# A change to a kernel

A Trainium2 kernel in raw Bass. Each change is traced through the code before it is run; then its result is given, and at the end why.

## The inputs

From the reference program:

~~~python
kernel_name = 'mk_gps_d1_gnn_r32_32dc75'
~~~

The reference program's inputs, by name, type and shape:

~~~text
x: float32 [96, 1024]
src: int32 [3072]
dst: int32 [3072]
edge_type_5: int32 [3072]
L0_gnn_edge_type_weights: float32 [4]
L0_gnn_wq: float32 [1024, 1024]
L0_gnn_bq: float32 [1024]
L0_gnn_wk: float32 [1024, 1024]
L0_gnn_bk: float32 [1024]
L0_gnn_wv: float32 [1024, 1024]
L0_gnn_bv: float32 [1024]
L0_gnn_wiq: float32 [1024, 1024]
L0_gnn_biq: float32 [1024]
L0_gnn_wik: float32 [1024, 1024]
L0_gnn_bik: float32 [1024]
L0_gnn_wiv: float32 [1024, 1024]
L0_gnn_biv: float32 [1024]
L0_gnn_wo: float32 [1024, 1024]
L0_gnn_bo: float32 [1024]
L0_mix_qkv_w: float32 [1024, 3072]
L0_mix_qkv_b: float32 [3072]
L0_mix_out_w: float32 [1024, 1024]
L0_mix_out_b: float32 [1024]
L0_mix_w1: float32 [1024, 128]
L0_mix_b1: float32 [128]
L0_mix_w2: float32 [128, 1024]
L0_mix_b2: float32 [1024]
L0_mix_g1: float32 [1024]
L0_mix_be1: float32 [1024]
L0_mix_g2: float32 [1024]
L0_mix_be2: float32 [1024]
L0_ffn_rhs: float32 [1024, 1024]
~~~

## The kernel

This version passes the check below. Parts that the changes do not touch are left out, as marked.

~~~python
from contextlib import ExitStack
import concourse.bass as bass
from concourse import mybir
F32 = mybir.dt.float32
BF16 = mybir.dt.bfloat16
I32 = mybir.dt.int32
ALU = mybir.AluOpType
ACT = mybir.ActivationFunctionType
AX = mybir.AxisListType
P = 128
N = 96
D = 1024
KT = D // P
H = 16
HD = D // H
E = 3072
EC = E // P
HALF = 512
TPB = KT // 2
LN_EPS = 1e-5
ATTN_EPS = 1e-6
ABSMAX_FLOOR = 1e-12
INT8_MAX = 127.0
ROUND = 1.5 * 2.0 ** 23
FAR = 1e30
DIGIT = 4
DIGIT0 = 80
ORDER = ["q", "mk", "mv", "mq", "k", "v", "q2", "ow", "k2", "v2", "w12", "wo"]
CHUNK = 2 * D
RING = 9
RHS_AFTER = 6
FIRST = {}
_n = 0
for _w in ORDER:
    FIRST[_w] = _n
    _n += 1 if _w == "w12" else 4
CHUNKS = _n
COLS = ["bq", "bk", "bv", "biq", "bik", "biv", "mqb", "mkb", "mvb", "outb", "g1", "be1", "g2", "be2"]
COL = {name: KT * i for i, name in enumerate(COLS)}
COL_B1 = KT * len(COLS)
NCOLS = COL_B1 + 1
def build(nc, x, weights, rhs, cols, rowbias, edge_cols, edge_rows, etw, out):
    assert CHUNKS % RING == 0
    with ExitStack() as ctx:
        sems = {}
        def ev(name):
            if name not in sems:
                sems[name] = ctx.enter_context(nc.semaphore(name))
            return sems[name]
        def sb(name, shape, dt=F32):
            return ctx.enter_context(nc.sbuf_tensor(name, shape, dt))
        ring = sb("ring", [P, RING, CHUNK])
        rhs_stage = sb("rhs_stage", [P, 2, CHUNK])
        rhs_q = sb("rhs_q", [P, 4, CHUNK], BF16)
        x_rows = sb("x_rows", [N, D])
        xn_rows = sb("xn_rows", [N, D])
        ln_rows = sb("ln_rows", [N, D])
        base_rows = sb("base_rows", [N, D])
        xnT = sb("xnT", [P, KT, N])
        lnT = sb("lnT", [P, KT, N])
        qT = sb("qT", [P, KT, N])
        kT = sb("kT", [P, KT, N])
        vT = sb("vT", [P, KT, N])
        mqT = sb("mqT", [P, KT, N])
        mkT = sb("mkT", [P, KT, N])
        mvT = sb("mvT", [P, KT, N])
        negT = sb("negT", [P, KT, N])
        expT = sb("expT", [P, KT, N])
        kf_rows = sb("kf_rows", [N, D])
        mv_rows = sb("mv_rows", [N, D])
        kvz = sb("kvz", [P, 2, KT, P])
        yT = sb("yT", [P, KT, N])
        late = sb("late", [P, E // 2 + EC * N // 2])
        cols_sb = sb("cols_sb", [P, NCOLS])
        rowb = sb("rowb", [2, D])
        hT = sb("hT", [P, N])
        ident = sb("ident", [P, P])
        identb = sb("identb", [P, P], BF16)
        upper = sb("upper", [P, P])
        blockm = sb("blockm", [P, P])
# ... lines 81 to 89 left out
        code = sb("code", [P, EC])
        is0 = sb("is0", [P, EC])
        junk = sb("junk", [P, P])
        dst_val = sb("dst_val", [P, EC, N], BF16)
        etw_sb = sb("etw_sb", [N, 4])
        sp_a = sb("sp_a", [N, 4])
        sp_b = sb("sp_b", [N, 4])
# ... lines 97 to 117 left out
        q8T = sb("q8T", [P, KT, N], BF16)
        eps = sb("eps", [N, 1])
        warm = sb("warm", [N, 1])
        y1T, owT = xnT, expT
        q2T, k2T, aT = mqT, mkT, vT
        y1_rows = kf_rows
        ln2_rows, ln2T = mv_rows, lnT
        probs = kvz[:, :, :, :].rearrange("p a b c -> p (a b c)")[0:N, 0:H * N].rearrange("p (h n) -> p h n", h=H)
        x1_rows, xl_rows = xn_rows, ln_rows
        q_rows = mv_rows[:, 0:D // 2].bitcast(BF16)
        probsT = late[0:N, 0:H * N].rearrange("p (h n) -> p h n", h=H)
        v2_rows = late[0:N, H * N:H * N + D]
        keyrow = late[0:2, 0:E // 2].bitcast(BF16)
        src_hot = late[:, E // 2:E // 2 + EC * N // 2].bitcast(BF16).rearrange("p (c n) -> p c n", c=EC)
        edge_row_i = rhs_q[:, :, :].rearrange("p a b -> p (a b)")[0:2, 0:2 * E].bitcast(I32)
        bank = [ctx.enter_context(nc.psum_tensor(f"bank{i}", [P, HALF], F32)) for i in range(8)]
        def slot(w, q):
            return ring[:, (FIRST[w] + q) % RING, :]
        def chunk_count(w, q):
            return FIRST[w] + q + 1
        def tiles(b):
            return bank[b][:, 0:TPB * N].rearrange("p (j n) -> p j n", j=TPB)
        def col(name, j0, j1):
            return cols_sb[:, COL[name] + j0:COL[name] + j1]
        def spread(ap, n):
            return ap.unsqueeze(2).to_broadcast([ap.shape[0], ap.shape[1], n])
        def group_heads(g):
            return range(8 * (g // 2) + g % 2, 8 * (g // 2) + 8, 2)
        block = ctx.enter_context(nc.Block())
        @block.sync
        def _(sp):
            sp.dma_start(x_rows[:, :], x).then_inc(ev("x_loaded"), 16)
            sp.dma_start(rowb[:, :], rowbias).then_inc(ev("rowb_loaded"), 16)
            for s in range(RING):
                sp.dma_start(ring[:, s, :], weights[s]).then_inc(ev(f"slot_full{s}"), 16)
            with sp.Fori(1, CHUNKS // RING) as r:
                for s in range(RING):
                    sp.wait_ge(ev("chunk_done"), r * RING + (s + 1 - RING))
                    sp.dma_start(ring[:, s, :], weights[bass.ds(r * RING + s, 1)].rearrange("a p n -> (a p) n"))\
                        .then_inc(ev(f"slot_full{s}"), 16)
            for h in range(2):
                sp.wait_ge(ev("out_ready"), h + 1)
                sp.dma_start(out[:, h * HALF:(h + 1) * HALF], x1_rows[:, h * HALF:(h + 1) * HALF])\
                    .then_inc(ev("out_stored"), 16)
            sp.wait_ge(ev("out_stored"), 32)
        @block.gpsimd
        def _(pool):
# ... lines 165 to 174 left out
            pool.iota(node_iota[:, :], [[1, N]], base=0, channel_multiplier=0,
                      allow_small_or_imprecise_dtypes=True).then_inc(ev("node_iota"), 1)
            pool.iota(digit_exp[:, :], [[DIGIT, EC]], base=DIGIT0, channel_multiplier=0).then_inc(ev("digit_exp"), 1)
            pool.wait_ge(ev("edge_rows_loaded"), 16)
            pool.tensor_copy(keyrow, edge_row_i).then_inc(ev("keyrow"), 1)
            pool.wait_ge(ev("edge_cols_loaded"), 16)
            pool.tensor_copy(edge_f[:, :, :], edge_i[:, :, :]).then_inc(ev("edge_f"), 1)
            pool.wait_ge(ev("x_loaded"), 16)
            pool.wait_ge(ev("rowbias_out"), 2)
            pool.tensor_tensor(base_rows[:, :], x_rows[:, :], base_rows[:, :], ALU.add).then_inc(ev("base0"), 1)
            pool.wait_ge(ev("chunk_done"), RHS_AFTER)
            for c in range(2):
                pool.dma_start(rhs_stage[:, c, :], rhs[c]).then_inc(ev(f"rhs_full{c}"), 16)
            for c in range(4):
                pool.wait_ge(ev("rhs_pmax"), c + 1)
                pool.partition_all_reduce(ramax[:, c % 2, :], ramax[:, c % 2, :], P,
                                          bass.bass_isa.ReduceOp.max).then_inc(ev("rhs_amax"), 1)
                if c + 2 < 4:
                    pool.wait_ge(ev("rhs_rounded"), c + 1)
                    pool.dma_start(rhs_stage[:, c % 2, :], rhs[c + 2]).then_inc(ev(f"rhs_full{c % 2}"), 16)
            pool.wait_ge(ev("base0"), 1)
            pool.wait_ge(ev("y1_rows"), 2)
            pool.tensor_tensor(base_rows[:, :], base_rows[:, :], y1_rows[:, :], ALU.add).then_inc(ev("base"), 1)
        @block.scalar
        def _(act):
            A = nc.scalar
            act.dma_start(edge_row_i, edge_rows).then_inc(ev("edge_rows_loaded"), 16)
            act.dma_start(edge_i[:, :, :], edge_cols).then_inc(ev("edge_cols_loaded"), 16)
            act.dma_start(cols_sb[:, :], cols).then_inc(ev("cols_loaded"), 16)
            act.dma_start(etw_sb[:, :], etw).then_inc(ev("etw_loaded"), 16)
            def deviation(i):
                act.wait_ge(ev("ln_stats"), i + 1)
                A.activation(sd[:, i:i + 1], mv[:, i, 1:2], ACT.Sqrt, bias=eps[:, :]).then_inc(ev("ln_sd"), 1)
            def add_bias(banks, h, dst, bias, name):
                for j in range(TPB * h, TPB * h + TPB):
                    ins = A.activation(dst[:, j, :], tiles(banks[h])[:, j % TPB, :], ACT.Identity,
                                       bias=col(bias, j, j + 1))
                ins.then_inc(ev(name), 1)
            def drain_T(w, banks, dst, bias, name):
                for h in range(2):
                    act.wait_ge(ev("chunk_done"), chunk_count(w, 2 * h + 1))
                    add_bias(banks, h, dst, bias, name)
            def copy_rows(dst, banks, ready, name):
                for h in range(2):
                    act.wait_ge(ev(ready), h + 1)
                    A.activation(dst[:, h * HALF:(h + 1) * HALF], bank[banks[h]][0:N, :], ACT.Copy).then_inc(ev(name), 1)
            def round_rhs(c):
                act.wait_ge(ev("rhs_scaled"), c + 1)
                st = rhs_stage[:, c % 2, :]
                A.activation(st, st, ACT.Copy, bias=ROUND).then_inc(ev("rhs_magic"), 1)
                act.wait_ge(ev("rhs_magic"), c + 1)
                A.activation(rhs_q[:, c, :], st, ACT.Copy, bias=-ROUND).then_inc(ev("rhs_rounded"), 1)
            act.wait_ge(ev("eps_set"), 1)
            A.activation(warm[:, :], eps[:, :], ACT.Sqrt).then_inc(ev("warm"), 1)
            deviation(0)
            act.wait_ge(ev("xn_tr"), 2)
            A.activation(xnT[:, TPB:KT, :], tiles(1), ACT.Copy).then_inc(ev("xnT_b"), 1)
            deviation(1)
            copy_rows(base_rows, (6, 7), "rowbias_ps", "rowbias_out")
            act.wait_ge(ev("etw_loaded"), 16)
            A.activation(sp_a[:, :], etw_sb[:, :], ACT.Abs).then_inc(ev("etw_abs"), 1)
            act.wait_ge(ev("etw_abs"), 1)
# ... lines 237 to 241 left out
            drain_T("mk", (0, 1), mkT, "mkb", "mkT")
            act.wait_ge(ev("mk_neg"), 1)
            A.activation(expT[:, :, :], negT[:, :, :], ACT.Exp).then_inc(ev("mk_exp"), 1)
            drain_T("mv", (2, 3), mvT, "mvb", "mvT")
            copy_rows(kf_rows, (4, 5), "kf_tr", "kf_rows")
            copy_rows(mv_rows, (6, 7), "mv_tr", "mv_rows")
            drain_T("mq", (0, 1), mqT, "mqb", "mqT")
            act.wait_ge(ev("mq_neg"), 1)
            A.activation(expT[:, :, :], negT[:, :, :], ACT.Exp).then_inc(ev("mq_exp"), 1)
            round_rhs(0)
            drain_T("k", (2, 3), kT, "bk", "kT")
            round_rhs(1)
            drain_T("v", (0, 1), vT, "bv", "vT")
            round_rhs(2)
            drain_T("q2", (2, 3), q2T, "biq", "q2T")
            round_rhs(3)
            drain_T("ow", (0, 1), owT, "outb", "owT")
            copy_rows(y1_rows, (4, 5), "y1_tr", "y1_rows")
            deviation(2)
            drain_T("k2", (2, 3), k2T, "bik", "k2T")
            for g in range(4):
                act.wait_ge(ev("scores_shifted"), g + 1)
                hs = group_heads(g)
                pg = probs[:, hs[0]:hs[-1] + 1:2, :]
                A.activation(pg, pg, ACT.Exp).then_inc(ev("probs_exp"), 1)
            act.wait_ge(ev("h_ps"), 1)
            A.activation(hT[:, :], bank[2][:, 0:N], ACT.Gelu, bias=cols_sb[:, COL_B1:COL_B1 + 1]).then_inc(ev("hT"), 1)
            act.wait_ge(ev("hT"), 1)
            A.activation(warm[:, :], eps[:, :], ACT.Sqrt).then_inc(ev("warm"), 1)
            act.wait_ge(ev("chunk_done"), chunk_count("v2", 3))
            for h in range(2):
                A.activation(v2_rows[:, h * HALF:(h + 1) * HALF], bank[h][0:N, :], ACT.Copy).then_inc(ev("v2_rows"), 1)
            for h in range(2):
                act.wait_ge(ev("pv_ps"), h + 1)
                add_bias((0, 1), h, aT, "biv", "aT")
            deviation(3)
# ... lines 278 to 285 left out
        def _(dve):
            V = nc.vector
# ... lines 288 to 304 left out
            def affine_T(banks, dst, g, b, ps_ready, name):
                for h in range(2):
                    js = slice(TPB * h, TPB * (h + 1))
                    dve.wait_ge(ev(ps_ready), h + 1)
                    V.tensor_tensor(dst[:, js, :], tiles(banks[h]), spread(col(g, js.start, js.stop), N), ALU.mult)\
                        .then_inc(ev(name + "_g"), 1)
                    dve.wait_ge(ev(name + "_g"), h + 1)
                    V.tensor_tensor(dst[:, js, :], dst[:, js, :], spread(col(b, js.start, js.stop), N), ALU.add)\
                        .then_inc(ev(name), 1)
            def features(src, neg, exp, ready, name):
                dve.wait_ge(ev(ready), 2)
                V.tensor_scalar(neg[:, :, :], src[:, :, :], 0.0, None, ALU.min).then_inc(ev(name + "_neg"), 1)
                dve.wait_ge(ev(name + "_exp"), 1)
                V.scalar_tensor_tensor(src[:, :, :], src[:, :, :], 0.0, exp[:, :, :], ALU.max, ALU.add)\
                    .then_inc(ev(name + "_feat"), 1)
# ... lines 320 to 332 left out
            V.tensor_copy(xnT[:, 0:TPB, :], tiles(0)).then_inc(ev("xnT_a"), 1)
# ... lines 334 to 345 left out
            V.tensor_tensor(code[:, :], etype, is0[:, :], ALU.add).then_inc(ev("code"), 1)
            dve.wait_ge(ev("code"), 1)
            dve.wait_ge(ev("digit"), 1)
            V.tensor_tensor(code[:, :], code[:, :], digit[:, :].bitcast(F32), ALU.mult).then_inc(ev("code"), 1)
            dve.wait_ge(ev("cols_loaded"), 16)
            affine_T((4, 5), lnT, "g1", "be1", "lnx_tr", "lnT")
            dve.wait_ge(ev("node_iota"), 1)
            iota_c = node_iota[:, :].unsqueeze(1).to_broadcast([P, EC, N])
            V.tensor_tensor(src_hot, iota_c, spread(esrc, N), ALU.is_equal).then_inc(ev("src_hot"), 1)
            V.tensor_tensor(dst_val[:, :, :], iota_c, spread(edst, N), ALU.is_equal).then_inc(ev("dst_hot"), 1)
            dve.wait_ge(ev("upper"), 1)
            dve.wait_ge(ev("keyc"), 1)
            for c in range(EC):
# ... lines 359 to 363 left out
                V.scalar_tensor_tensor(junk[:, :], bank[b][:, (c % TPB) * P:(c % TPB + 1) * P], keyc[:, c:c + 1],
                                       upper[:, :], ALU.is_equal, ALU.mult, accum_out=dup[:, c:c + 1])\
                    .then_inc(ev("dup"), 1)
            dve.wait_ge(ev("dup"), EC)
            V.scalar_tensor_tensor(code[:, :], dup[:, :], 0.0, code[:, :], ALU.is_equal, ALU.mult).then_inc(ev("code"), 1)
            dve.wait_ge(ev("code"), 3)
            dve.wait_ge(ev("dst_hot"), 1)
            V.tensor_tensor(dst_val[:, :, :], dst_val[:, :, :], spread(code[:, :], N), ALU.mult).then_inc(ev("dst_val"), 1)
            dve.wait_ge(ev("etw_ln"), 1)
            V.scalar_tensor_tensor(wmask[:, :], etw_sb[:, :], 0.0, sp_a[:, :], ALU.max, ALU.add).then_inc(ev("wmask"), 1)
            features(mkT, negT, expT, "mkT", "mk")
            dve.wait_ge(ev("mk_feat"), 1)
# ... lines 376 to 404 left out
            def max_rhs(c):
                dve.wait_ge(ev(f"rhs_full{c % 2}"), 16 * (c // 2 + 1))
                V.tensor_reduce(ramax[:, c % 2, :], rhs_stage[:, c % 2, :].rearrange("p (k n) -> p n k", k=KT),
                                AX.X, ALU.max, apply_absolute_value=True).then_inc(ev("rhs_pmax"), 1)
            def scale_rhs(c):
                st = rhs_stage[:, c % 2, :].rearrange("p (k n) -> p k n", k=KT)
                dve.wait_ge(ev("rhs_amax"), c + 1)
                sc = rscale[:, c * 256:(c + 1) * 256]
                V.tensor_scalar(sc, ramax[:, c % 2, :], ABSMAX_FLOOR, 1.0 / INT8_MAX, ALU.max, ALU.mult)\
                    .then_inc(ev("rhs_scale"), 1)
                dve.wait_ge(ev("rhs_scale"), c + 1)
                V.reciprocal(rinv[:, c % 2, :], sc).then_inc(ev("rhs_inv"), 1)
                dve.wait_ge(ev("rhs_inv"), c + 1)
                V.tensor_tensor(st, st, rinv[:, c % 2, :].unsqueeze(1).to_broadcast([P, KT, 256]), ALU.mult)\
                    .then_inc(ev("rhs_div"), 1)
                dve.wait_ge(ev("rhs_div"), c + 1)
                V.tensor_scalar(st, st, INT8_MAX, -INT8_MAX, ALU.min, ALU.max).then_inc(ev("rhs_scaled"), 1)
            max_rhs(0)
            max_rhs(1)
            scale_rhs(0)
            features(mqT, negT, expT, "mqT", "mq")
            dve.wait_ge(ev("z_sb"), 1)
            dve.wait_ge(ev("blockm"), 2)
            V.tensor_tensor(kvz[:, 1, :, :], blockm[:, :].unsqueeze(1).to_broadcast([P, KT, P]),
                            spread(z_sb[:, :], P), ALU.mult).then_inc(ev("kv"), 1)
            for h in range(2):
                dve.wait_ge(ev("kv_ps"), h + 1)
                V.tensor_tensor(kvz[:, 0, TPB * h:TPB * (h + 1), :], bank[4 + h][:, :].rearrange("p (j n) -> p j n", j=TPB),
                                blockm[:, :].unsqueeze(1).to_broadcast([P, TPB, P]), ALU.mult).then_inc(ev("kv"), 1)
            scale_rhs(1)
            for h in range(2):
                js = slice(TPB * h, TPB * (h + 1))
                dve.wait_ge(ev("den_ps"), h + 1)
                V.tensor_scalar(negT[:, js, :], tiles(6 + h), ATTN_EPS, None, ALU.max).then_inc(ev("den"), 1)
            dve.wait_ge(ev("den"), 2)
            V.reciprocal(negT[:, :, :], negT[:, :, :]).then_inc(ev("rden"), 1)
            dve.wait_ge(ev("rden"), 1)
            for h in range(2):
                js = slice(TPB * h, TPB * (h + 1))
                V.tensor_tensor(yT[:, js, :], tiles(4 + h), negT[:, js, :], ALU.mult).then_inc(ev("yT"), 1)
            for c in (2, 3):
                max_rhs(c)
                scale_rhs(c)
            for h in range(2):
                js = slice(TPB * h, TPB * (h + 1))
                dve.wait_ge(ev("owT"), h + 1)
                V.tensor_tensor(y1T[:, js, :], xnT[:, js, :], owT[:, js, :], ALU.add).then_inc(ev("y1T"), 1)
            layer_norm(2, y1_rows[:, :], ln2_rows[:, :], "y1_rows", (1, 2))
            affine_T((2, 3), ln2T, "g2", "be2", "ln2_tr", "ln2T")
            dve.wait_ge(ev("mask"), 4)
            def shift_scores(g):
                hs = group_heads(g)
                pg = probs[:, hs[0]:hs[-1] + 1:2, :]
# ... lines 458 to 479 left out
                shift_scores(g)
                normalise(g - 1)
            normalise(3)
            for g in range(4):
                hs = group_heads(g)
                dve.wait_ge(ev("probs_tr"), g + 1)
                V.tensor_copy(probsT[:, hs[0]:hs[-1] + 1:2, :], tiles(4 + g)[0:N, :, :]).then_inc(ev("probsT"), 1)
            dve.wait_ge(ev("base"), 1)
            for h in range(2):
                cs = slice(h * HALF, (h + 1) * HALF)
                dve.wait_ge(ev("wo_ps"), h + 1)
                V.tensor_tensor(x1_rows[:, cs], bank[2 + h][0:N, :], base_rows[:, cs], ALU.add).then_inc(ev("x1"), 1)
# ... lines 492 to 528 left out
        def _(pe):
            T = nc.tensor
            def chunk_arrived(w, q):
                c = FIRST[w] + q
                pe.wait_ge(ev(f"slot_full{c % RING}"), 16 * (c // RING + 1))
            def project_T(w, src, banks, q):
                chunk_arrived(w, q)
                for j in (2 * q, 2 * q + 1):
                    for k in range(KT):
                        ins = T.matmul(tiles(banks[j // TPB])[:, j % TPB, :],
                                       slot(w, q)[:, ((j % 2) * KT + k) * P:((j % 2) * KT + k + 1) * P],
                                       src[:, k, :], start=(k == 0), stop=(k == KT - 1))
                ins.then_inc(ev("chunk_done"), 1)
            def rows_to_T(src, banks, name):
                for h in range(2):
                    for j in range(TPB * h, TPB * h + TPB):
                        ins = T.transpose(tiles(banks[h])[:, j % TPB, :], src[:, j * P:(j + 1) * P], ident[0:N, 0:N])
                    ins.then_inc(ev(name), 1)
            def T_to_rows(src, banks, name):
                for h in range(2):
                    for j in range(TPB * h, TPB * h + TPB):
                        ins = T.transpose(bank[banks[h]][0:N, (j % TPB) * P:(j % TPB + 1) * P], src[:, j, :], ident[:, :])
                    ins.then_inc(ev(name), 1)
            def keys(r):
                pe.wait_ge(ev("rowbias_out"), 2)
                if r:
                    pe.wait_ge(ev("dup"), 8 * r)
                for b in range(2):
                    o = (2 * r + b) * HALF
                    T.matmul(bank[6 + b][:, :], keyw[:, :], keyrow[:, o:o + HALF], start=True, stop=True)\
                        .then_inc(ev("keys_ps"), 1)
# ... lines 560 to 575 left out
            keys(0)
            project_T("q", xnT, (2, 3), 2)
            project_T("q", xnT, (2, 3), 3)
            pe.wait_ge(ev("lnT"), 2)
            project_T("mk", lnT, (0, 1), 0)
            keys(1)
            project_T("mk", lnT, (0, 1), 1)
            project_T("mk", lnT, (0, 1), 2)
            keys(2)
            project_T("mk", lnT, (0, 1), 3)
            pe.wait_ge(ev("qT"), 2)
            project_T("mv", lnT, (2, 3), 0)
            project_T("mv", lnT, (2, 3), 1)
# ... lines 589 to 603 left out
            T_to_rows(mvT, (6, 7), "mv_tr")
            project_T("mq", lnT, (0, 1), 2)
            project_T("mq", lnT, (0, 1), 3)
            project_T("k", xnT, (2, 3), 0)
            project_T("k", xnT, (2, 3), 1)
            pe.wait_ge(ev("kf_rows"), 2)
            pe.wait_ge(ev("mv_rows"), 2)
            for j in range(KT):
                js = slice(j * P, (j + 1) * P)
                ins = T.matmul(bank[4 + j // TPB][:, (j % TPB) * P:(j % TPB + 1) * P], kf_rows[:, js], mv_rows[:, js],
                               start=True, stop=True)
                if j % TPB == TPB - 1:
                    ins.then_inc(ev("kv_ps"), 1)
            project_T("k", xnT, (2, 3), 2)
            project_T("k", xnT, (2, 3), 3)
            pe.wait_ge(ev("mqT"), 2)
            project_T("v", xnT, (0, 1), 0)
            pe.wait_ge(ev("kv"), 3)
            pe.wait_ge(ev("mq_feat"), 1)
            for what in range(2):
                for j in range(KT):
                    ins = T.matmul(tiles(4 + 2 * what + j // TPB)[:, j % TPB, :], kvz[:, what, j, :], mqT[:, j, :],
                                   start=True, stop=True)
                    if what == 1 and j % TPB == TPB - 1:
                        ins.then_inc(ev("den_ps"), 1)
            for q in range(1, 4):
                project_T("v", xnT, (0, 1), q)
            pe.wait_ge(ev("kT"), 2)
            for q in range(4):
                project_T("q2", qT, (2, 3), q)
            pe.wait_ge(ev("vT"), 2)
            pe.wait_ge(ev("yT"), 2)
            for q in range(4):
                project_T("ow", yT, (0, 1), q)
            pe.wait_ge(ev("q2T"), 2)
            project_T("k2", kT, (2, 3), 0)
            pe.wait_ge(ev("y1T"), 2)
            T_to_rows(y1T, (4, 5), "y1_tr")
            for q in range(1, 4):
                project_T("k2", kT, (2, 3), q)
            def project_rows(w, src, banks, q, start):
                chunk_arrived(w, q)
                for k in (2 * q, 2 * q + 1):
                    for h in range(2):
                        ins = T.matmul(bank[banks[h]][0:N, :], src[:, k, :],
                                       slot(w, q)[:, (k % 2) * D + h * HALF:(k % 2) * D + (h + 1) * HALF],
                                       start=start and k == 0, stop=(k == KT - 1), skip_group_check=True)
                ins.then_inc(ev("chunk_done"), 1)
            pe.wait_ge(ev("owT"), 2)
            project_rows("v2", vT, (0, 1), 0, True)
            pe.wait_ge(ev("k2T"), 2)
            pe.wait_ge(ev("y1_rows"), 2)
            for g in range(4):
                for i, h in enumerate(group_heads(g)):
# ... lines 658 to 720 left out
def kernel(**inputs):
# ... lines 722 to 738 left out
    weights = np.ascontiguousarray(np.concatenate([parts[w] for w in ORDER]))
# ... lines 740 to 755 left out
    aps = [nc.dram_tensor(n, v.shape, mybir.dt.from_np(v.dtype), kind="ExternalInput").ap() for n, v in arrays.items()]
    out = nc.dram_tensor("out_rows", (N, D), F32, kind="ExternalOutput").ap()
# ... lines 758 to 761 left out
~~~

## The check

Each version is built for the chip and then run in the instruction-level simulator with its race detector on. The run must end, and the outputs must be finite and agree with the reference within bounds. A version can fail by a data race, a semaphore race, a deadlock, NaN or inf, wrong values, a read of memory that it has not written, or a refusal by the build. The simulator fills memory that was never written with NaN and refuses most reads of bytes that still belong to an earlier tile.

## Change 1, to the kernel above

~~~diff
--- before.py
+++ after.py
@@ -4,6 +4,7 @@
 F32 = mybir.dt.float32
 BF16 = mybir.dt.bfloat16
 I32 = mybir.dt.int32
+F32R = mybir.dt.float32r
 ALU = mybir.AluOpType
 ACT = mybir.ActivationFunctionType
 AX = mybir.AxisListType
@@ -27,20 +28,24 @@
 DIGIT0 = 80
 ORDER = ["q", "mk", "mv", "mq", "k", "v", "q2", "ow", "k2", "v2", "w12", "wo"]
 CHUNK = 2 * D
-RING = 9
-RHS_AFTER = 6
+RING = 5
+SPLIT = ["k", "v", "q2", "ow", "k2"]
+PART_BUFS = 5
+RHS_ROUND = [3, 5, 6, 7]
 FIRST = {}
 _n = 0
 for _w in ORDER:
     FIRST[_w] = _n
     _n += 1 if _w == "w12" else 4
 CHUNKS = _n
+SPLIT0 = FIRST[SPLIT[0]]
+TILE = CHUNK // 2
 COLS = ["bq", "bk", "bv", "biq", "bik", "biv", "mqb", "mkb", "mvb", "outb", "g1", "be1", "g2", "be2"]
 COL = {name: KT * i for i, name in enumerate(COLS)}
 COL_B1 = KT * len(COLS)
 NCOLS = COL_B1 + 1
 def build(nc, x, weights, rhs, cols, rowbias, edge_cols, edge_rows, etw, out):
-    assert CHUNKS % RING == 0
+    assert all(FIRST[w] == SPLIT0 + 4 * i for i, w in enumerate(SPLIT))
     with ExitStack() as ctx:
         sems = {}
         def ev(name):
@@ -50,6 +55,9 @@
         def sb(name, shape, dt=F32):
             return ctx.enter_context(nc.sbuf_tensor(name, shape, dt))
         ring = sb("ring", [P, RING, CHUNK])
+        w_hi = sb("w_hi", [P, PART_BUFS, TILE], F32R)
+        w_lo = sb("w_lo", [P, PART_BUFS, TILE], F32R)
+        splitT = sb("splitT", [P, 2, KT, 2, N], F32R)
         rhs_stage = sb("rhs_stage", [P, 2, CHUNK])
         rhs_q = sb("rhs_q", [P, 4, CHUNK], BF16)
         x_rows = sb("x_rows", [N, D])
@@ -66,13 +74,9 @@
         mvT = sb("mvT", [P, KT, N])
         negT = sb("negT", [P, KT, N])
         expT = sb("expT", [P, KT, N])
-        kf_rows = sb("kf_rows", [N, D])
-        mv_rows = sb("mv_rows", [N, D])
         kvz = sb("kvz", [P, 2, KT, P])
-        yT = sb("yT", [P, KT, N])
         late = sb("late", [P, E // 2 + EC * N // 2])
         cols_sb = sb("cols_sb", [P, NCOLS])
-        rowb = sb("rowb", [2, D])
         hT = sb("hT", [P, N])
         ident = sb("ident", [P, P])
         identb = sb("identb", [P, P], BF16)
@@ -90,7 +94,6 @@
         code = sb("code", [P, EC])
         is0 = sb("is0", [P, EC])
         junk = sb("junk", [P, P])
-        dst_val = sb("dst_val", [P, EC, N], BF16)
         etw_sb = sb("etw_sb", [N, 4])
         sp_a = sb("sp_a", [N, 4])
         sp_b = sb("sp_b", [N, 4])
@@ -118,21 +121,36 @@
         q8T = sb("q8T", [P, KT, N], BF16)
         eps = sb("eps", [N, 1])
         warm = sb("warm", [N, 1])
-        y1T, owT = xnT, expT
-        q2T, k2T, aT = mqT, mkT, vT
+        kf_rows, mv_rows = ln_rows, xn_rows
+        yT, y1T, owT = mkT, xnT, expT
+        q2T, k2T, aT = mqT, negT, vT
         y1_rows = kf_rows
         ln2_rows, ln2T = mv_rows, lnT
         probs = kvz[:, :, :, :].rearrange("p a b c -> p (a b c)")[0:N, 0:H * N].rearrange("p (h n) -> p h n", h=H)
         x1_rows, xl_rows = xn_rows, ln_rows
-        q_rows = mv_rows[:, 0:D // 2].bitcast(BF16)
+        q_rows = late[0:N, 0:D // 2].bitcast(BF16)
         probsT = late[0:N, 0:H * N].rearrange("p (h n) -> p h n", h=H)
         v2_rows = late[0:N, H * N:H * N + D]
         keyrow = late[0:2, 0:E // 2].bitcast(BF16)
         src_hot = late[:, E // 2:E // 2 + EC * N // 2].bitcast(BF16).rearrange("p (c n) -> p c n", c=EC)
+        dst_val = rhs_stage[:, 0, 0:EC * N // 2].bitcast(BF16).rearrange("p (c n) -> p c n", c=EC)
+        rowb = kvz[:, 0, :, :].rearrange("p a b -> p (a b)")[0:2, :]
         edge_row_i = rhs_q[:, :, :].rearrange("p a b -> p (a b)")[0:2, 0:2 * E].bitcast(I32)
         bank = [ctx.enter_context(nc.psum_tensor(f"bank{i}", [P, HALF], F32)) for i in range(8)]
         def slot(w, q):
             return ring[:, (FIRST[w] + q) % RING, :]
+        def split_of(w):
+            return splitT[:, {"k": 0, "v": 0, "q2": 1, "ow": 0, "k2": 1}[w], :, :, :]
+        def split_tile(u):
+            return ring[:, (SPLIT0 + u // 2) % RING, (u % 2) * TILE:(u % 2 + 1) * TILE]
+        def low_on_pool(u):
+            return u % 3 == 2
+        def low_count(u):
+            return sum(low_on_pool(i) == low_on_pool(u) for i in range(u + 1))
+        def split_bank(s):
+            return (2, 3, 0, 1)[s % 4]
+        def products(s):
+            return bank[split_bank(s)][:, 0:4 * N].rearrange("p (j s n) -> p j s n", j=2, s=2)
         def chunk_count(w, q):
             return FIRST[w] + q + 1
         def tiles(b):
@@ -150,11 +168,24 @@
             sp.dma_start(rowb[:, :], rowbias).then_inc(ev("rowb_loaded"), 16)
             for s in range(RING):
                 sp.dma_start(ring[:, s, :], weights[s]).then_inc(ev(f"slot_full{s}"), 16)
-            with sp.Fori(1, CHUNKS // RING) as r:
-                for s in range(RING):
-                    sp.wait_ge(ev("chunk_done"), r * RING + (s + 1 - RING))
-                    sp.dma_start(ring[:, s, :], weights[bass.ds(r * RING + s, 1)].rearrange("a p n -> (a p) n"))\
-                        .then_inc(ev(f"slot_full{s}"), 16)
+            def load_rhs(c):
+                if c < 2:
+                    sp.wait_ge(ev("edge_ps"), 1)
+                else:
+                    sp.wait_ge(ev("rhs_rounded"), c - 1)
+                sp.dma_start(rhs_stage[:, c % 2, :], rhs[c]).then_inc(ev(f"rhs_full{c % 2}"), 16)
+            r0 = 1
+            for c, r1 in enumerate(RHS_ROUND):
+                with sp.Fori(r0, r1 + 1) as r:
+                    for s in range(RING):
+                        sp.wait_ge(ev("chunk_done"), r * RING + (s + 1 - RING))
+                        sp.dma_start(ring[:, s, :], weights[bass.ds(r * RING + s, 1)].rearrange("a p n -> (a p) n"))\
+                            .then_inc(ev(f"slot_full{s}"), 16)
+                load_rhs(c)
+                r0 = r1 + 1
+            for c in range(r0 * RING, CHUNKS):
+                sp.wait_ge(ev("chunk_done"), c + 1 - RING)
+                sp.dma_start(ring[:, c % RING, :], weights[c]).then_inc(ev(f"slot_full{c % RING}"), 16)
             for h in range(2):
                 sp.wait_ge(ev("out_ready"), h + 1)
                 sp.dma_start(out[:, h * HALF:(h + 1) * HALF], x1_rows[:, h * HALF:(h + 1) * HALF])\
@@ -175,26 +206,45 @@
             pool.iota(node_iota[:, :], [[1, N]], base=0, channel_multiplier=0,
                       allow_small_or_imprecise_dtypes=True).then_inc(ev("node_iota"), 1)
             pool.iota(digit_exp[:, :], [[DIGIT, EC]], base=DIGIT0, channel_multiplier=0).then_inc(ev("digit_exp"), 1)
-            pool.wait_ge(ev("edge_rows_loaded"), 16)
-            pool.tensor_copy(keyrow, edge_row_i).then_inc(ev("keyrow"), 1)
             pool.wait_ge(ev("edge_cols_loaded"), 16)
             pool.tensor_copy(edge_f[:, :, :], edge_i[:, :, :]).then_inc(ev("edge_f"), 1)
             pool.wait_ge(ev("x_loaded"), 16)
             pool.wait_ge(ev("rowbias_out"), 2)
             pool.tensor_tensor(base_rows[:, :], x_rows[:, :], base_rows[:, :], ALU.add).then_inc(ev("base0"), 1)
-            pool.wait_ge(ev("chunk_done"), RHS_AFTER)
-            for c in range(2):
-                pool.dma_start(rhs_stage[:, c, :], rhs[c]).then_inc(ev(f"rhs_full{c}"), 16)
-            for c in range(4):
+            pool.wait_ge(ev("code"), 3)
+            pool.wait_ge(ev("dst_hot"), 1)
+            pool.tensor_tensor(dst_val, dst_val, spread(code[:, :], N), ALU.mult).then_inc(ev("dst_val"), 1)
+            def low_acts(i, src, w):
+                pool.wait_ge(ev("acts_hi"), i + 1)
+                pool.tensor_tensor(split_of(w)[:, :, 1, :], src[:, :, :], split_of(w)[:, :, 0, :], ALU.subtract)\
+                    .then_inc(ev("acts_lo"), 1)
+            def low_weights(u0, u1):
+                for u in range(u0, u1):
+                    if low_on_pool(u):
+                        pool.wait_ge(ev("w_hi"), u + 1)
+                        pool.tensor_tensor(w_lo[:, u % PART_BUFS, :], split_tile(u), w_hi[:, u % PART_BUFS, :],
+                                           ALU.subtract).then_inc(ev("w_lo_pool"), 1)
+            def amax_rhs(c):
                 pool.wait_ge(ev("rhs_pmax"), c + 1)
                 pool.partition_all_reduce(ramax[:, c % 2, :], ramax[:, c % 2, :], P,
                                           bass.bass_isa.ReduceOp.max).then_inc(ev("rhs_amax"), 1)
-                if c + 2 < 4:
-                    pool.wait_ge(ev("rhs_rounded"), c + 1)
-                    pool.dma_start(rhs_stage[:, c % 2, :], rhs[c + 2]).then_inc(ev(f"rhs_full{c % 2}"), 16)
+            low_acts(0, xnT, "k")
+            low_weights(0, 5)
+            low_acts(1, qT, "q2")
+            low_weights(5, 14)
+            low_weights(14, 20)
+            amax_rhs(0)
+            low_acts(2, yT, "ow")
+            low_weights(20, 26)
+            low_acts(3, kT, "k2")
+            low_weights(26, 32)
+            amax_rhs(1)
+            low_weights(32, 40)
             pool.wait_ge(ev("base0"), 1)
             pool.wait_ge(ev("y1_rows"), 2)
             pool.tensor_tensor(base_rows[:, :], base_rows[:, :], y1_rows[:, :], ALU.add).then_inc(ev("base"), 1)
+            amax_rhs(2)
+            amax_rhs(3)
         @block.scalar
         def _(act):
             A = nc.scalar
@@ -224,12 +274,34 @@
                 A.activation(st, st, ACT.Copy, bias=ROUND).then_inc(ev("rhs_magic"), 1)
                 act.wait_ge(ev("rhs_magic"), c + 1)
                 A.activation(rhs_q[:, c, :], st, ACT.Copy, bias=-ROUND).then_inc(ev("rhs_rounded"), 1)
+            def drain_low(w, q, dst, bias):
+                act.wait_ge(ev("chunk_done"), chunk_count(w, q))
+                for j in range(2):
+                    t = 2 * q + j
+                    ins = A.activation(dst[:, t, :], products(FIRST[w] + q - SPLIT0)[:, j, 1, :], ACT.Identity,
+                                       bias=col(bias, t, t + 1))
+                ins.then_inc(ev("low_drained"), 1)
+            def high_acts(src, w):
+                A.activation(split_of(w)[:, :, 0, :], src[:, :, :], ACT.Copy).then_inc(ev("acts_hi"), 1)
+            def high_weights(u0, u1):
+                for u in range(u0, u1):
+                    c = SPLIT0 + u // 2
+                    act.wait_ge(ev(f"slot_full{c % RING}"), 16 * (c // RING + 1))
+                    if u >= PART_BUFS:
+                        last = u - PART_BUFS
+                        if last % 2:
+                            act.wait_ge(ev("chunk_done"), SPLIT0 + last // 2 + 1)
+                        else:
+                            act.wait_ge(ev("half_done"), last // 2 + 1)
+                    A.activation(w_hi[:, u % PART_BUFS, :], split_tile(u), ACT.Copy).then_inc(ev("w_hi"), 1)
             act.wait_ge(ev("eps_set"), 1)
             A.activation(warm[:, :], eps[:, :], ACT.Sqrt).then_inc(ev("warm"), 1)
             deviation(0)
             act.wait_ge(ev("xn_tr"), 2)
             A.activation(xnT[:, TPB:KT, :], tiles(1), ACT.Copy).then_inc(ev("xnT_b"), 1)
             deviation(1)
+            act.wait_ge(ev("edge_rows_loaded"), 16)
+            A.activation(keyrow, edge_row_i, ACT.Copy).then_inc(ev("keyrow"), 1)
             copy_rows(base_rows, (6, 7), "rowbias_ps", "rowbias_out")
             act.wait_ge(ev("etw_loaded"), 16)
             A.activation(sp_a[:, :], etw_sb[:, :], ACT.Abs).then_inc(ev("etw_abs"), 1)
@@ -242,23 +314,68 @@
             drain_T("mk", (0, 1), mkT, "mkb", "mkT")
             act.wait_ge(ev("mk_neg"), 1)
             A.activation(expT[:, :, :], negT[:, :, :], ACT.Exp).then_inc(ev("mk_exp"), 1)
+            act.wait_ge(ev("xnT_a"), 1)
+            act.wait_ge(ev("xnT_b"), 1)
+            high_acts(xnT, "k")
+            act.wait_ge(ev("qT"), 2)
+            high_acts(qT, "q2")
             drain_T("mv", (2, 3), mvT, "mvb", "mvT")
+            high_weights(0, 2)
+            high_weights(2, 4)
             copy_rows(kf_rows, (4, 5), "kf_tr", "kf_rows")
             copy_rows(mv_rows, (6, 7), "mv_tr", "mv_rows")
+            high_weights(4, 5)
             drain_T("mq", (0, 1), mqT, "mqb", "mqT")
             act.wait_ge(ev("mq_neg"), 1)
             A.activation(expT[:, :, :], negT[:, :, :], ACT.Exp).then_inc(ev("mq_exp"), 1)
+            high_weights(5, 7)
+            drain_low("k", 0, kT, "bk")
+            high_weights(7, 9)
+            drain_low("k", 1, kT, "bk")
+            high_weights(9, 11)
+            drain_low("k", 2, kT, "bk")
+            high_weights(11, 13)
+            drain_low("k", 3, kT, "bk")
+            high_weights(13, 15)
+            drain_low("v", 0, vT, "bv")
+            high_weights(15, 17)
+            drain_low("v", 1, vT, "bv")
+            high_weights(17, 19)
+            drain_low("v", 2, vT, "bv")
+            high_weights(19, 21)
+            drain_low("v", 3, vT, "bv")
+            act.wait_ge(ev("yT"), 2)
+            act.wait_ge(ev("chunk_done"), chunk_count("v", 3))
+            high_acts(yT, "ow")
+            high_weights(21, 23)
+            drain_low("q2", 0, q2T, "biq")
+            high_weights(23, 25)
+            drain_low("q2", 1, q2T, "biq")
+            high_weights(25, 27)
             round_rhs(0)
-            drain_T("k", (2, 3), kT, "bk", "kT")
-            round_rhs(1)
-            drain_T("v", (0, 1), vT, "bv", "vT")
-            round_rhs(2)
-            drain_T("q2", (2, 3), q2T, "biq", "q2T")
-            round_rhs(3)
-            drain_T("ow", (0, 1), owT, "outb", "owT")
+            drain_low("q2", 2, q2T, "biq")
+            high_weights(27, 29)
+            drain_low("q2", 3, q2T, "biq")
+            act.wait_ge(ev("kT"), 4)
+            act.wait_ge(ev("chunk_done"), chunk_count("q2", 3))
+            high_acts(kT, "k2")
+            high_weights(29, 31)
+            drain_low("ow", 0, owT, "outb")
+            high_weights(31, 33)
+            drain_low("ow", 1, owT, "outb")
+            high_weights(33, 35)
+            drain_low("ow", 2, owT, "outb")
+            high_weights(35, 37)
+            drain_low("ow", 3, owT, "outb")
+            high_weights(37, 40)
+            drain_low("k2", 0, k2T, "bik")
+            drain_low("k2", 1, k2T, "bik")
             copy_rows(y1_rows, (4, 5), "y1_tr", "y1_rows")
             deviation(2)
-            drain_T("k2", (2, 3), k2T, "bik", "k2T")
+            drain_low("k2", 2, k2T, "bik")
+            drain_low("k2", 3, k2T, "bik")
+            round_rhs(1)
+            round_rhs(2)
             for g in range(4):
                 act.wait_ge(ev("scores_shifted"), g + 1)
                 hs = group_heads(g)
@@ -271,6 +388,7 @@
             act.wait_ge(ev("chunk_done"), chunk_count("v2", 3))
             for h in range(2):
                 A.activation(v2_rows[:, h * HALF:(h + 1) * HALF], bank[h][0:N, :], ACT.Copy).then_inc(ev("v2_rows"), 1)
+            round_rhs(3)
             for h in range(2):
                 act.wait_ge(ev("pv_ps"), h + 1)
                 add_bias((0, 1), h, aT, "biv", "aT")
@@ -347,12 +465,12 @@
             dve.wait_ge(ev("code"), 1)
             dve.wait_ge(ev("digit"), 1)
             V.tensor_tensor(code[:, :], code[:, :], digit[:, :].bitcast(F32), ALU.mult).then_inc(ev("code"), 1)
-            dve.wait_ge(ev("cols_loaded"), 16)
-            affine_T((4, 5), lnT, "g1", "be1", "lnx_tr", "lnT")
             dve.wait_ge(ev("node_iota"), 1)
             iota_c = node_iota[:, :].unsqueeze(1).to_broadcast([P, EC, N])
             V.tensor_tensor(src_hot, iota_c, spread(esrc, N), ALU.is_equal).then_inc(ev("src_hot"), 1)
-            V.tensor_tensor(dst_val[:, :, :], iota_c, spread(edst, N), ALU.is_equal).then_inc(ev("dst_hot"), 1)
+            dve.wait_ge(ev("cols_loaded"), 16)
+            affine_T((4, 5), lnT, "g1", "be1", "lnx_tr", "lnT")
+            V.tensor_tensor(dst_val, iota_c, spread(edst, N), ALU.is_equal).then_inc(ev("dst_hot"), 1)
             dve.wait_ge(ev("upper"), 1)
             dve.wait_ge(ev("keyc"), 1)
             for c in range(EC):
@@ -366,9 +484,6 @@
                     .then_inc(ev("dup"), 1)
             dve.wait_ge(ev("dup"), EC)
             V.scalar_tensor_tensor(code[:, :], dup[:, :], 0.0, code[:, :], ALU.is_equal, ALU.mult).then_inc(ev("code"), 1)
-            dve.wait_ge(ev("code"), 3)
-            dve.wait_ge(ev("dst_hot"), 1)
-            V.tensor_tensor(dst_val[:, :, :], dst_val[:, :, :], spread(code[:, :], N), ALU.mult).then_inc(ev("dst_val"), 1)
             dve.wait_ge(ev("etw_ln"), 1)
             V.scalar_tensor_tensor(wmask[:, :], etw_sb[:, :], 0.0, sp_a[:, :], ALU.max, ALU.add).then_inc(ev("wmask"), 1)
             features(mkT, negT, expT, "mkT", "mk")
@@ -419,38 +534,90 @@
                     .then_inc(ev("rhs_div"), 1)
                 dve.wait_ge(ev("rhs_div"), c + 1)
                 V.tensor_scalar(st, st, INT8_MAX, -INT8_MAX, ALU.min, ALU.max).then_inc(ev("rhs_scaled"), 1)
-            max_rhs(0)
-            max_rhs(1)
-            scale_rhs(0)
+            def low_weights(u0, u1):
+                for u in range(u0, u1):
+                    if not low_on_pool(u):
+                        dve.wait_ge(ev("w_hi"), u + 1)
+                        V.tensor_tensor(w_lo[:, u % PART_BUFS, :], split_tile(u), w_hi[:, u % PART_BUFS, :],
+                                        ALU.subtract).then_inc(ev("w_lo_dve"), 1)
+            def drain_split(w, q, dst, name):
+                s = FIRST[w] + q - SPLIT0
+                dve.wait_ge(ev("low_drained"), s + 1)
+                V.tensor_tensor(dst[:, 2 * q:2 * q + 2, :], products(s)[:, :, 0, :], dst[:, 2 * q:2 * q + 2, :], ALU.add)\
+                    .then_inc(ev(name), 1)
+            def take_kv(h):
+                dve.wait_ge(ev("kv_ps"), h + 1)
+                V.tensor_tensor(kvz[:, 0, TPB * h:TPB * (h + 1), :], bank[4 + h][:, :].rearrange("p (j n) -> p j n", j=TPB),
+                                blockm[:, :].unsqueeze(1).to_broadcast([P, TPB, P]), ALU.mult).then_inc(ev("kv"), 1)
+            def attend(h):
+                js = slice(TPB * h, TPB * (h + 1))
+                dve.wait_ge(ev("den_ps"), h + 1)
+                V.tensor_scalar(negT[:, js, :], tiles(6 + h), ATTN_EPS, None, ALU.max).then_inc(ev("den"), 1)
+                dve.wait_ge(ev("den"), h + 1)
+                V.reciprocal(negT[:, js, :], negT[:, js, :]).then_inc(ev("rden"), 1)
+                dve.wait_ge(ev("rden"), h + 1)
+                V.tensor_tensor(yT[:, js, :], tiles(4 + h), negT[:, js, :], ALU.mult).then_inc(ev("yT"), 1)
+            def add_xn(h):
+                js = slice(TPB * h, TPB * (h + 1))
+                dve.wait_ge(ev("owT"), 2 * h + 2)
+                V.tensor_tensor(y1T[:, js, :], xnT[:, js, :], owT[:, js, :], ALU.add).then_inc(ev("y1T"), 1)
+            low_weights(0, 5)
             features(mqT, negT, expT, "mqT", "mq")
             dve.wait_ge(ev("z_sb"), 1)
             dve.wait_ge(ev("blockm"), 2)
             V.tensor_tensor(kvz[:, 1, :, :], blockm[:, :].unsqueeze(1).to_broadcast([P, KT, P]),
                             spread(z_sb[:, :], P), ALU.mult).then_inc(ev("kv"), 1)
-            for h in range(2):
-                dve.wait_ge(ev("kv_ps"), h + 1)
-                V.tensor_tensor(kvz[:, 0, TPB * h:TPB * (h + 1), :], bank[4 + h][:, :].rearrange("p (j n) -> p j n", j=TPB),
-                                blockm[:, :].unsqueeze(1).to_broadcast([P, TPB, P]), ALU.mult).then_inc(ev("kv"), 1)
+            low_weights(5, 7)
+            drain_split("k", 0, kT, "kT")
+            low_weights(7, 9)
+            drain_split("k", 1, kT, "kT")
+            take_kv(0)
+            take_kv(1)
+            low_weights(9, 11)
+            drain_split("k", 2, kT, "kT")
+            low_weights(11, 13)
+            drain_split("k", 3, kT, "kT")
+            low_weights(13, 15)
+            drain_split("v", 0, vT, "vT")
+            low_weights(15, 17)
+            attend(0)
+            drain_split("v", 1, vT, "vT")
+            low_weights(17, 19)
+            drain_split("v", 2, vT, "vT")
+            attend(1)
+            low_weights(19, 21)
+            drain_split("v", 3, vT, "vT")
+            low_weights(21, 23)
+            max_rhs(0)
+            drain_split("q2", 0, q2T, "q2T")
+            low_weights(23, 25)
+            drain_split("q2", 1, q2T, "q2T")
+            low_weights(25, 27)
+            scale_rhs(0)
+            drain_split("q2", 2, q2T, "q2T")
+            low_weights(27, 29)
+            drain_split("q2", 3, q2T, "q2T")
+            low_weights(29, 31)
+            drain_split("ow", 0, owT, "owT")
+            low_weights(31, 33)
+            drain_split("ow", 1, owT, "owT")
+            add_xn(0)
+            low_weights(33, 35)
+            drain_split("ow", 2, owT, "owT")
+            low_weights(35, 37)
+            drain_split("ow", 3, owT, "owT")
+            add_xn(1)
+            low_weights(37, 40)
+            drain_split("k2", 0, k2T, "k2T")
+            drain_split("k2", 1, k2T, "k2T")
+            max_rhs(1)
+            drain_split("k2", 2, k2T, "k2T")
+            drain_split("k2", 3, k2T, "k2T")
             scale_rhs(1)
-            for h in range(2):
-                js = slice(TPB * h, TPB * (h + 1))
-                dve.wait_ge(ev("den_ps"), h + 1)
-                V.tensor_scalar(negT[:, js, :], tiles(6 + h), ATTN_EPS, None, ALU.max).then_inc(ev("den"), 1)
-            dve.wait_ge(ev("den"), 2)
-            V.reciprocal(negT[:, :, :], negT[:, :, :]).then_inc(ev("rden"), 1)
-            dve.wait_ge(ev("rden"), 1)
-            for h in range(2):
-                js = slice(TPB * h, TPB * (h + 1))
-                V.tensor_tensor(yT[:, js, :], tiles(4 + h), negT[:, js, :], ALU.mult).then_inc(ev("yT"), 1)
-            for c in (2, 3):
-                max_rhs(c)
-                scale_rhs(c)
-            for h in range(2):
-                js = slice(TPB * h, TPB * (h + 1))
-                dve.wait_ge(ev("owT"), h + 1)
-                V.tensor_tensor(y1T[:, js, :], xnT[:, js, :], owT[:, js, :], ALU.add).then_inc(ev("y1T"), 1)
+            max_rhs(2)
             layer_norm(2, y1_rows[:, :], ln2_rows[:, :], "y1_rows", (1, 2))
             affine_T((2, 3), ln2T, "g2", "be2", "ln2_tr", "ln2T")
+            scale_rhs(2)
             dve.wait_ge(ev("mask"), 4)
             def shift_scores(g):
                 hs = group_heads(g)
@@ -485,6 +652,8 @@
                 dve.wait_ge(ev("probs_tr"), g + 1)
                 V.tensor_copy(probsT[:, hs[0]:hs[-1] + 1:2, :], tiles(4 + g)[0:N, :, :]).then_inc(ev("probsT"), 1)
             dve.wait_ge(ev("base"), 1)
+            max_rhs(3)
+            scale_rhs(3)
             for h in range(2):
                 cs = slice(h * HALF, (h + 1) * HALF)
                 dve.wait_ge(ev("wo_ps"), h + 1)
@@ -539,6 +708,20 @@
                                        slot(w, q)[:, ((j % 2) * KT + k) * P:((j % 2) * KT + k + 1) * P],
                                        src[:, k, :], start=(k == 0), stop=(k == KT - 1))
                 ins.then_inc(ev("chunk_done"), 1)
+            def project_split(w, q, bank_free, count):
+                s = FIRST[w] + q - SPLIT0
+                acts = split_of(w)
+                pe.wait_ge(ev(bank_free), count)
+                for j in range(2):
+                    u = 2 * s + j
+                    pe.wait_ge(ev("w_lo_pool" if low_on_pool(u) else "w_lo_dve"), low_count(u))
+                    for k in range(KT):
+                        ks = slice(k * P, (k + 1) * P)
+                        T.matmul(products(s)[:, j, :, :], w_hi[:, u % PART_BUFS, ks], acts[:, k, :, :],
+                                 start=(k == 0), stop=False, skip_group_check=True)
+                        ins = T.matmul(products(s)[:, j, 0, :], w_lo[:, u % PART_BUFS, ks], acts[:, k, 0, :],
+                                       start=False, stop=(k == KT - 1), skip_group_check=True)
+                    ins.then_inc(ev("chunk_done" if j else "half_done"), 1)
             def rows_to_T(src, banks, name):
                 for h in range(2):
                     for j in range(TPB * h, TPB * h + TPB):
@@ -576,13 +759,12 @@
             keys(0)
             project_T("q", xnT, (2, 3), 2)
             project_T("q", xnT, (2, 3), 3)
+            keys(1)
             pe.wait_ge(ev("lnT"), 2)
             project_T("mk", lnT, (0, 1), 0)
-            keys(1)
-            project_T("mk", lnT, (0, 1), 1)
-            project_T("mk", lnT, (0, 1), 2)
             keys(2)
-            project_T("mk", lnT, (0, 1), 3)
+            for q in range(1, 4):
+                project_T("mk", lnT, (0, 1), q)
             pe.wait_ge(ev("qT"), 2)
             project_T("mv", lnT, (2, 3), 0)
             project_T("mv", lnT, (2, 3), 1)
@@ -604,8 +786,9 @@
             T_to_rows(mvT, (6, 7), "mv_tr")
             project_T("mq", lnT, (0, 1), 2)
             project_T("mq", lnT, (0, 1), 3)
-            project_T("k", xnT, (2, 3), 0)
-            project_T("k", xnT, (2, 3), 1)
+            pe.wait_ge(ev("acts_lo"), 1)
+            project_split("k", 0, "mvT", 2)
+            project_split("k", 1, "mvT", 2)
             pe.wait_ge(ev("kf_rows"), 2)
             pe.wait_ge(ev("mv_rows"), 2)
             for j in range(KT):
@@ -614,10 +797,9 @@
                                start=True, stop=True)
                 if j % TPB == TPB - 1:
                     ins.then_inc(ev("kv_ps"), 1)
-            project_T("k", xnT, (2, 3), 2)
-            project_T("k", xnT, (2, 3), 3)
-            pe.wait_ge(ev("mqT"), 2)
-            project_T("v", xnT, (0, 1), 0)
+            project_split("k", 2, "mqT", 2)
+            project_split("k", 3, "mqT", 2)
+            project_split("v", 0, "kT", 1)
             pe.wait_ge(ev("kv"), 3)
             pe.wait_ge(ev("mq_feat"), 1)
             for what in range(2):
@@ -627,20 +809,20 @@
                     if what == 1 and j % TPB == TPB - 1:
                         ins.then_inc(ev("den_ps"), 1)
             for q in range(1, 4):
-                project_T("v", xnT, (0, 1), q)
-            pe.wait_ge(ev("kT"), 2)
+                project_split("v", q, "kT", q + 1)
+            pe.wait_ge(ev("acts_lo"), 2)
             for q in range(4):
-                project_T("q2", qT, (2, 3), q)
-            pe.wait_ge(ev("vT"), 2)
-            pe.wait_ge(ev("yT"), 2)
+                project_split("q2", q, "vT", q + 1)
+            pe.wait_ge(ev("acts_lo"), 3)
             for q in range(4):
-                project_T("ow", yT, (0, 1), q)
-            pe.wait_ge(ev("q2T"), 2)
-            project_T("k2", kT, (2, 3), 0)
+                project_split("ow", q, "q2T", q + 1)
+            pe.wait_ge(ev("acts_lo"), 4)
+            project_split("k2", 0, "owT", 1)
+            project_split("k2", 1, "owT", 2)
             pe.wait_ge(ev("y1T"), 2)
             T_to_rows(y1T, (4, 5), "y1_tr")
-            for q in range(1, 4):
-                project_T("k2", kT, (2, 3), q)
+            for q in range(2, 4):
+                project_split("k2", q, "owT", q + 1)
             def project_rows(w, src, banks, q, start):
                 chunk_arrived(w, q)
                 for k in (2 * q, 2 * q + 1):
@@ -649,9 +831,8 @@
                                        slot(w, q)[:, (k % 2) * D + h * HALF:(k % 2) * D + (h + 1) * HALF],
                                        start=start and k == 0, stop=(k == KT - 1), skip_group_check=True)
                 ins.then_inc(ev("chunk_done"), 1)
-            pe.wait_ge(ev("owT"), 2)
+            pe.wait_ge(ev("k2T"), 4)
             project_rows("v2", vT, (0, 1), 0, True)
-            pe.wait_ge(ev("k2T"), 2)
             pe.wait_ge(ev("y1_rows"), 2)
             for g in range(4):
                 for i, h in enumerate(group_heads(g)):
~~~

### Trace

1. Hunks, in diff order.
- Constants: F32R; RING 9→5; RHS_AFTER removed; SPLIT, PART_BUFS=5, RHS_ROUND=[3,5,6,7], SPLIT0, TILE=1024. The divisibility assert is replaced.
- Memory: w_hi, w_lo and splitT are added. kf_rows, mv_rows, yT, rowb and dst_val become aliases of ln_rows, xn_rows, mkT, kvz and rhs_stage slot 0. k2T moves to negT, q_rows to late.
- Helpers: split_of, split_tile, low_on_pool, low_count, split_bank, products (banks 2,3,0,1).
- sync: weight rounds broken up by load_rhs, plus a tail loop.
- gpsimd: keyrow and the rhs DMAs leave; the dst_val multiply, low_acts, low_weights and amax_rhs arrive.
- scalar: keyrow, high_acts, high_weights, drain_low; round_rhs calls move.
- vector: src_hot moves earlier; low_weights, drain_split, take_kv, attend, add_xn; max_rhs and scale_rhs move.
- tensor: project_split replaces project_T for k, v, q2, ow, k2; keys(1) and keys(2) move.

2. Numbering. FIRST: q 0, mk 4, mv 8, mq 12, k 16, v 20, q2 24, ow 28, k2 32, v2 36, w12 40, wo 41; CHUNKS=45. SPLIT0=16, so split chunks are s=0..19 and tiles u=0..39. Fori rounds 1..7 cover chunks 5..39 and the tail covers 40..44. No chunk is skipped.

3. Space. The ring loses 32768 bytes; w_hi, w_lo and splitT add 20480+20480+12288; the removed tensors give back 4096+4096+3072+4096+4608. The net is +512 bytes per partition. The total cannot be formed, since the allocations at lines 81–89 and 97–117 are left out.

4. Does load_rhs(0) overwrite dst_val too soon? It waits `ev("edge_ps"), 1`. The increment is in a left-out part. By its name it follows the edge matmuls, but nothing printed confirms it. Load 2 waits rhs_rounded 1 and load 3 waits rhs_rounded 2, so each refills a released slot.

5. Aliases. kvz[:,0] is overwritten by take_kv only after kv_ps, later on TensorE than the rowbias matmul; the Trainium skill's TensorE page says matmuls complete in program order. negT as k2T: ACT passed `ev("yT"), 2` before any k2 drain, so attend has finished reading it. splitT slot 0 is rewritten for ow behind chunk_done 24, after v; slot 1 for k2 behind chunk_done 28, after q2.

6. PSUM math. products(s) takes 2·2·96=384 of 512 floats, so one bank. j=1's start clears the bank's written-bits when j=0 is already complete; the PSUM page says only bits are cleared, not data. The slots hold wh·xh+wl·xh and wh·xl, and the two drains add them with the bias. Bank reuse waits on the DVE drain four chunks earlier (v0 waits kT 1), and drain_split itself waits low_drained, so ACT and DVE do not meet in a bank.

7. w_hi and w_lo reuse: tile u needs PE to have finished u-5. ACT waits half_done for even `last`, chunk_done for odd. Pool and DVE write w_lo only after w_hi reaches u+1, so both buffers are protected. The question left is whether this five-deep chain fits the fixed order on each queue.

8. First trips. ACT makes u=0..4 with no release wait (chunks 16–18 load at chunk_done 12–14). DVE does 0,1,3,4; Pool does 2. Then u=5 needs half_done 1: PE on k0, tile 0, can run (mvT 2, acts_lo 1). u=6 needs chunk_done 17. k1 needs u=2 (Pool) and u=3. DVE's features(mq) lies after low_weights(0,5) and ACT's drain of mq after high_weights(4,5), so neither blocks. This part advances.

9. Middle: the first amax. Pool runs low_weights(14,20), giving 14 and 17, then amax_rhs(0) waits rhs_pmax 1. DVE reaches max_rhs(0) after low_weights(21,23), which needs w_hi 23, that is u=22. Its release is last=17: chunk_done 25, q2 chunk 0, tiles 16 (DVE) and 17 (Pool). Tile 17 was done before amax_rhs(0). DVE arrives, and Pool is freed before tile 20 is due. No cycle here.

10. The second amax needs the same test. Pool's lines:
`low_weights(26, 32)`
`amax_rhs(1)`
`low_weights(32, 40)`
range(26,32) with u%3==2 gives 26 and 29. So before amax_rhs(1), w_lo_pool has counted 2,5,8,11,14,17,20,23,26,29 = 10. Tile 32 satisfies 32%3==2 and belongs to Pool, but sits after amax_rhs(1), which waits `ev("rhs_pmax"), 2`.

11. Who supplies the second rhs_pmax? Only max_rhs increments it; max_rhs(0) gave 1. DVE's order is add_xn(1), low_weights(37, 40), drain_split k2 0, drain_split k2 1, max_rhs(1). In low_weights(37,40), u=37 has 37%3==1, hence DVE waits `ev("w_hi"), u + 1` = 38.

12. Who supplies w_hi 38? ACT, high_weights(37, 40), u=37: last=32, even, so it waits `ev("half_done"), last // 2 + 1` = 17. half_done rises once per split chunk at j=0, so the 17th is s=16, k2 chunk 0, tile u=32. PE there waits w_lo_pool at low_count(32) = 11 (2,5,...,32).

13. The loop closes: Pool at rhs_pmax 2 → DVE at w_hi 38 → ACT at half_done 17 → PE at w_lo_pool 11 → Pool. No other line increments any of the four. ACT, DVE and Pool do not take a later program line past a blocked wait, and PE cannot run k2 matmuls without that count. Arrival time of rhs[1] does not matter.

14. Is the point reached? u=35 and u=36 need last=30 and 31, both DVE tiles done in low_weights(29,31) and (31,33). ow 1 uses tiles 26 and 27, ow 2 uses 28 and 29; Pool did 26 and 29 after low_acts(3), fed by high_acts(kT). Chunk 34 loads at chunk_done 30. So all engines arrive at the loop.

15. Remaining places, briefly. keys(1) before the lnT wait needs dup 8, which depends on keys(0), affine_T and lnx_tr; lnx_tr's issue is left out. SP stops at load_rhs(3) only behind rhs_rounded 2, downstream of the same loop. The F32R operands meet at the matmul as a pair, and no printed rule refuses them.

16. Weighing: the four-engine cycle holds on every schedule, late in the k2 projection, before any output is stored. No race or build refusal shows in the printed lines ahead of it. The forecast is that the run stops with Pool, DVE, ACT and PE waiting on each other.

Verdict before the run: it deadlocks (chance of passing: 3 in 100).

### Result

The version deadlocked.

~~~text
DeadlockException: Deadlock detected!
simulate(): machine quiescent with 59 timeline(s) still parked — deadlock:
  core 0 I-2003: parked on SemWait { wait: SyncWait { sync_type: semaphore, id: 130, ant_name: Some("w_lo_pool"), wait_mode: sem_ge_imm, wait_value: Some(11), wait_reg: None }, receive_overhead_ns: 29 }
  core 0 I-2021: parked on Devic
~~~

## Trying a fix

Steps 10 to 13 found this cycle: I-2003 on w_lo_pool 11 is TensorE waiting for tile 32, placed after Pool's amax_rhs(1). The second record is cut. Pool must supply tile 35 too before max_rhs(1), so amax_rhs(1) belongs after low_weights(32, 40).

~~~diff
--- before.py
+++ after.py
@@ -239,6 +239,6 @@
             low_acts(3, kT, "k2")
             low_weights(26, 32)
+            low_weights(32, 40)
             amax_rhs(1)
-            low_weights(32, 40)
             pool.wait_ge(ev("base0"), 1)
             pool.wait_ge(ev("y1_rows"), 2)
~~~

Tile 32 now feeds k2 chunk 0 and tile 35 feeds chunk 1 with no wait on rhs_pmax. Tile 38 needs only chunk_done 33, so Pool reaches amax_rhs(1) before scale_rhs(1) needs rhs_amax 2. The order of loads, rounding and later amax calls also closes on the printed lines. No count or space changes. The remaining risk is the left-out attention and output code, where the new aliases could hide a race that this deadlock preceded. Chance of passing: 82 in 100.

The patched version deadlocked.

~~~text
DeadlockException: Deadlock detected!
simulate(): machine quiescent with 31 timeline(s) still parked — deadlock:
  core 0 I-210: parked on SemWait { wait: SyncWait { sync_type: semaphore, id: 111, ant_name: Some("rhs_rounded"), wait_mode: sem_ge_imm, wait_value: Some(2), wait_reg: None }, receive_overhead_ns: 0 }
  core 0 I-2151: parked on SemWait { wait: SyncWait { sync_type: semaphore, id: 222, ant_name: Some("k2T"), wait_mode: sem_ge_imm, wait_value: Some(4), wait_reg: None }, receive_overhead_ns: 12 }
  core 0 I-2319: parked on DeviceAcquire { device: Engine { engine: Pool, component: WAIT_STAGE }, role: OTHER, parts: DeviceParts { mask: 65535, mode: 0 } }
  core 0 I-2357: parked on DeviceAcquire { device: Engine { engine: Activation, component: WAIT_STAGE }, role: OTHER, parts: DeviceParts { mask: 65535, mode: 0 } }
[cut]
~~~

### A second try, on top of the first

The first fault is gone: TensorE has passed every k2 chunk, and a second cycle shows. I-2151 waits for k2T 4; I-210 is SP in load_rhs(3), waiting for rhs_rounded 2; the Pool and Activation records name no semaphore, and the message is cut. ACT runs deviation(2) before drain_low("k2", 2, ...), and it waits ln_stats 3. By its name and index that likely comes from layer_norm(2), which DVE runs after drain_split("k2", 2, ...). That drain waits low_drained 19, which ACT raises only in the k2 2 drain behind deviation(2). The change set this off by letting ACT and DVE share each drain. The repair must give both low drains first, and deviation(2) before round_rhs(2), whose scaling follows the layer norm. Behind round_rhs(1) it also frees load_rhs(3).

~~~diff
--- before.py
+++ after.py
@@ -372,8 +372,8 @@
             drain_low("k2", 1, k2T, "bik")
             copy_rows(y1_rows, (4, 5), "y1_tr", "y1_rows")
-            deviation(2)
             drain_low("k2", 2, k2T, "bik")
             drain_low("k2", 3, k2T, "bik")
             round_rhs(1)
+            deviation(2)
             round_rhs(2)
             for g in range(4):
~~~

ACT raises low_drained 19 and 20 once TensorE finishes, so DVE supplies k2T 4 and rhs_scaled 2. round_rhs(1) then gives rhs_rounded 2, and deviation(2) meets a layer norm that waits on nothing later in ACT's order. round_rhs(2) still follows it. Counts and space stay the same. The attention and output parts have not been reached yet, so a race or wait in left-out lines remains possible. Chance of passing: 82 in 100.

The patched version passed the check.

The run confirms that both reorderings together end both deadlocks; the patched version was not run on a chip. They cure the faults and keep the split. Neither moved call could have completed where the change had put it.

The first forecast was false that the order "closes on the printed lines": `deviation(2)` blocked it. Its "needs only chunk_done 33" omits `slot_full0`. The second try's account of `layer_norm(2)` guesses at left-out lines.

## Why change 1 failed

Rule, from the code: a count blocks for ever when its only increment stands behind a wait that depends on that count. Before the change Pool made no weight parts, so none of its reductions stood in front of a part that the reduction's own input needed.

The second rule: where two engines share a drain, neither may stand, between its own shares, at a wait that the other satisfies only after a share that needs the first engine's later one. Before the change `drain_T` kept the k2 drain on scalar alone, and vector's layer norm stood behind no part of it.

A chip would hang too (not run): these are semaphore waits in in-order streams, and the Trainium skill's page on debugging hangs lists an unsatisfiable set of waits as a cause.

The trace in hindsight. The forecast was right, and steps 10 to 13 decided it; they hold. The trace omitted a second cycle at `deviation(2)`, ahead of `drain_low("k2", 2, k2T, "bik")`. The run of the first patch stopped on it, and the patched version passes. Its printed message names no `ln_stats` wait, so that ACT stood at `deviation(2)` is inferred from the wait for `k2T` 4 and from the second patch passing. Step 15 put `rhs_rounded` 2 behind the first loop alone; it stood behind `deviation(2)` too. Step 16 placed the first cycle "late in the k2 projection", which is false: TensorE stops at tile 32, before the first k2 matmul. Step 4 rested on the left-out increment of `edge_ps`, and step 15 on the left-out `lnx_tr` issue; the passing run met no fault at either. It also shows that the program builds, so the float32r operands draw no refusal and the space sum that step 3 left open fits.

To carry over. When tiles of one stream are dealt to several engines in fixed program order, count each engine's share up to every unrelated wait placed between them, and follow that wait back through the buffer-release waits to see whether it needs the next tile. Do the same for drains that two engines share, and go on to the end of each queue after the first cycle is found.
